# A change to a kernel

A Trainium2 kernel in raw Bass. Each change is traced through the code before it is run; then its result is given, and at the end why.

## The inputs

From the reference program:

~~~python
kernel_name = 'mk_vit_tower_d2_tok_img256_r4_dd1f3c'
~~~

The reference program's inputs, by name, type and shape:

~~~text
x: float32 [8, 3, 128, 128]
L0_tok_conv_w: float32 [64, 3, 16, 16]
L0_tok_conv_b: float32 [64]
L0_tok_ln_w: float32 [64]
L0_tok_ln_b: float32 [64]
L0_tok_qkv_w: float32 [192, 64]
L0_tok_qkv_b: float32 [192]
L0_tok_proj_w: float32 [64, 64]
L0_tok_proj_b: float32 [64]
L0_tok_ff_w1: float32 [256, 64]
L0_tok_ff_b1: float32 [256]
L0_tok_ff_w2: float32 [64, 256]
L0_tok_ff_b2: float32 [64]
L0_attn_Wq: float32 [64, 64]
L0_attn_bq: float32 [64]
L0_attn_Wk: float32 [64, 64]
L0_attn_bk: float32 [64]
L0_attn_Wv: float32 [64, 64]
L0_attn_bv: float32 [64]
L0_ffn_ln1_w: float32 [64]
L0_ffn_ln2_w: float32 [64]
L0_ffn_wq: float32 [64, 64]
L0_ffn_wk: float32 [32, 64]
L0_ffn_wv: float32 [32, 64]
L0_ffn_wo: float32 [64, 64]
L0_ffn_router_w: float32 [8, 64]
L0_ffn_w1: float32 [8, 170, 64]
L0_ffn_w2: float32 [8, 64, 170]
L0_ffn_w3: float32 [8, 170, 64]
L1_attn_Wqkv: float32 [192, 64]
L1_attn_ln1_g: float32 [64]
L1_attn_ln1_b: float32 [64]
L1_attn_W1: float32 [64, 64]
L1_attn_b1: float32 [64]
L1_attn_W2: float32 [64, 64]
L1_attn_b2: float32 [64]
L1_attn_ln2_g: float32 [64]
L1_attn_ln2_b: float32 [64]
L1_ffn_gate_w: float32 [64, 8]
L1_ffn_gate_b: float32 [8]
L1_ffn_w1: float32 [8, 64, 256]
L1_ffn_b1: float32 [8, 256]
L1_ffn_w2: float32 [8, 256, 64]
L1_ffn_b2: float32 [8, 64]
~~~

## The kernel

This version passes the check below. Parts that the changes do not touch are left out, as marked.

~~~python
from contextlib import ExitStack
import numpy as np
import concourse.bass as bass
from concourse import mybir
F32 = mybir.dt.float32
F32R = mybir.dt.float32r
BF16 = mybir.dt.bfloat16
U32 = mybir.dt.uint32
ALU = mybir.AluOpType
ACT = mybir.ActivationFunctionType
AX_X = mybir.AxisListType.X
P = 128
B, D, N = 8, 64, 64
T = B * N
NC = T // P
KC = 3 * 16 * 16 // P
HF = 256
NE = 8
HID = int(8 / 3 * D)
HC = -(-NE * HID // P)
HALF = T // 2
CAP = -(-5 * T // (4 * NE))
NEG = -1e30
NORMS = ["emb", "pre_attn", "pre_ffn", "rms", "pre_l1", "l1a", "l1b", "pre_moe"]
WARM0 = 12
RING = 4
LAG = 2
BY_POOL = [i % 4 != 3 for i in range(HC)]
FLOAT_MAX = float(np.finfo(np.float32).max)
INF_TO = 1e4
def layout(parts):
    at, n = {}, 0
    for name, width in parts:
        at[name] = (n, n + width)
        n += width
    return at, n
ROWS, ROWS_N = layout([("ln_w", D), ("ln_b", D), ("pe", D), ("ff_b2", D), ("ln1_g", D), ("ln1_b", D),
                       ("ln2_g", D), ("ln2_b", D)])
COLS, COLS_N = layout([("conv_b", 1), ("ff_b2", 1), ("ln1_w", 1), ("ln2_w", 1), ("moe_b1", 2 * NE)])
# ... lines 40 to 43 left out
CON, CON_N = layout([("ident", P), ("mask8", 8), ("vmask8", D), ("mask4", 4), ("vmask4", D), ("cos", N),
                     ("sin", N), ("causal", N), ("pair", P), ("bm", 72), ("iota8", NE), ("slots", CAP),
                     ("slotid", 1), ("expert", NE)])
def vit_tower(nc: bass.Bass, pat, wconv, rows, cols, w65, w64, ff2, f13, fw2, m1, m2, mb2, con, sel, tri, out):
    with ExitStack() as ctx:
        def sb(name, shape, dt=F32):
            return ctx.enter_context(nc.sbuf_tensor(name, shape, dt))
        def sem(name):
            return ctx.enter_context(nc.semaphore(name))
        ps = ctx.enter_context(nc.psum_tensor("ps", [P, 8, 512], F32))
        rows_s = sb("rows_s", [P, ROWS_N])
        cols_s = sb("cols_s", [P, COLS_N])
# ... lines 56 to 59 left out
        m2_s = sb("m2_s", [P, NE, 2, D])
        mb2_s = sb("mb2_s", [CAP, NE, D])
# ... lines 62 to 64 left out
        def row(name):
            return rows_s[:, ROWS[name][0]:ROWS[name][1]]
        def col(name, n=P):
            return cols_s[0:n, COLS[name][0]:COLS[name][1]]
        def w5(name):
            return w65_s[:, W65[name][0]:W65[name][1]]
        def w4(name):
            return w64_s[:, W64[name][0]:W64[name][1]]
        def con_(name, n=P):
            return con_s[0:n, CON[name][0]:CON[name][1]]
        ident = con_("ident")
        idle = sb("idle", [P, 512], BF16)
# ... lines 77 to 83 left out
        def stats_tiles(name):
            return sb(name + "_st", [P, NC, 6]), sb(name + "_mv", [P, NC, 2]), sb(name + "_ve", [P, NC, 2]), \
                sb(name + "_rs", [P, NC, 2])
        ln = {k: stats_tiles(k) for k in NORMS}
        yn = sb("yn", [P, NC, D])
        h0 = sb("h0", [P, NC, D])
# ... lines 90 to 139 left out
        lex1 = sb("lex1", [P, NC, 8])
        lsu1 = sb("lsu1", [P, NC])
        prob = sb("prob", [P, NC])
        oh1 = sb("oh1", [P, NC, 8])
        oh1b = sb("oh1b", [P, NC, 8], BF16)
        code = sb("code", [P, NC])
        with ExitStack() as first_stages:
            def early(name, shape, dt=F32):
                return first_stages.enter_context(nc.sbuf_tensor(name, shape, dt))
# ... lines 149 to 194 left out
        x7s = sb("x7s", [P, NC, 2, D], F32R)
        posn = sb("posn", [P, NC, 8])
        codt = sb("codt", [P, NC, 8])
        keep = sb("keep", [P, NC, 8])
        with ExitStack() as first_experts:
            def moe(name, shape, dt=F32):
                return first_experts.enter_context(nc.sbuf_tensor(name, shape, dt))
# ... lines 202 to 205 left out
        disp = sb("disp", [P, NC, NE, CAP], F32R)
        bufT = sb("bufT", [P, NE, CAP], F32R)
        codb = sb("codb", [CAP, T])
        combT = sb("combT", [CAP, NE, T], F32R)
        hid = sb("hid", [P, NE, 2, CAP])
        ybf = sb("ybf", [CAP, NE, D])
        ybs = sb("ybs", [CAP, NE, 2, D], F32R)
        yt1 = sb("yt1", [P, NC, D])
        yt2 = sb("yt2", [P, NC, D])
        yt3 = sb("yt3", [P, NC, D])
        finite = sb("finite", [P, NC, D], U32)
        above = sb("above", [P, NC, D])
        below = sb("below", [P, NC, D])
        ynum = sb("ynum", [P, NC, D])
        h6 = sb("h6", [P, NC, D])
        in_conv, in_pat, in_small, in_w, in_big = sem("in_conv"), [sem("in_pat0"), sem("in_pat1")], \
            sem("in_small"), sem("in_w"), sem("in_big")
        out_stored = sem("out_stored")
        dve_step, act_step, pool_step = sem("dve_step"), sem("act_step"), sem("pool_step")
        S = {}
        for name in """idle late_setup hgh hgl_pool hgl_dve setup mconst conv_ps conv_f conv_t h0 h0_ps h0T ff1a_ps g0
            ff2a_ps fT qk8_ps v8_ps k8 k8x v8 s8_ps s8 p8 pT8_ps pT8 o8_ps o8 o8T_ps o8T proj_ps h1 h1T_ps
            h1T ff1b_ps g1 ff2b_ps h2 n2 n2T_ps n2T aqk_ps av_ps aqk av sa_ps sa pa paT_ps paT oa_ps h3 r3
            r3T_ps r3T q4_ps k4_ps v4_ps q4bd k4x v4 s4_ps s4 p4 pT4_ps pT4 o4_ps o4 o4T_ps o4T wo_ps x4 fl
            flT_ps fs rt_ps lse lexp gpart gT_ps gT split a_ps b_ps gc_ps asil hgb moe_ps moeT moeTb_ps h4
            x5 x5T_ps x5T lq_ps lkv_ps eq ek phq phk kv_ps kv t5_ps y5 x1 x1T_ps x1T l1h_ps g5 l1y_ps y6 x7
            x7T_ps x7T g_ps lse1 lex1 oh1b cum_ps disp bufT_ps bufT code cod_ps codb combT hid_ps hid y_ps
# ... lines 233 to 235 left out
        def norm_count(name, h):
            return 2 * NORMS.index(name) + h + 1
        def half(h):
            return slice(h * HALF, (h + 1) * HALF)
        def chunks(h):
            return slice(2 * h, 2 * h + 2)
        def tok(c):
            return slice(c * P, (c + 1) * P)
        def bank(h, i):
            return ps[:, 4 * h + i, :]
        @block.sync
        def _(sp):
            sp.dma_start(wconv_s[:], wconv).then_inc(in_conv, 16)
            sp.dma_start(pat_s[:, :, half(0)], pat[:, :, half(0)]).then_inc(in_pat[0], 16)
            sp.dma_start(con_s[:], con).then_inc(in_small, 16)
            sp.dma_start(cols_s[:], cols).then_inc(in_small, 16)
            sp.dma_start(rows_s[:], rows).then_inc(in_small, 16)
            sp.dma_start(pat_s[:, :, half(1)], pat[:, :, half(1)]).then_inc(in_pat[1], 16)
            sp.dma_start(w65_s[:], w65).then_inc(in_w, 16)
            sp.dma_start(ff2_s[:], ff2).then_inc(in_w, 16)
            sp.dma_start(w64_s[:], w64).then_inc(in_w, 16)
            sp.dma_start(f13_s[:], f13).then_inc(in_big, 16)
            sp.dma_start(m1_s[:], m1).then_inc(in_big, 16)
            sp.dma_start(fw2_s[:], fw2).then_inc(in_big, 16)
            sp.dma_start(sel_f[:], sel).then_inc(in_big, 16)
            sp.dma_start(m2_s[:], m2).then_inc(in_big, 16)
            sp.dma_start(mb2_s[:], mb2).then_inc(in_big, 16)
            sp.dma_start(tri_f[:], tri).then_inc(in_big, 16)
            sp.wait_ge(S["h6"], 2)
            sp.dma_start(out.rearrange("(c p) d -> p c d", p=P), h6[:]).then_inc(out_stored, 16)
            sp.wait_ge(out_stored, 16)
        @block.gpsimd
        def _(pool):
            pool.memset(mhalf[:], -0.5).then_inc(S["mconst"], 1)
            pool.memset(q_bd[:], 0.0)
            pool.memset(q4_bd[:], 0.0).then_inc(S["setup"], 1)
            def rsqrt(name, n):
                for h in range(2):
                    pool.wait_ge(S["variance"], norm_count(name, h))
                    ve, rs = ln[name][2], ln[name][3]
                    pool.tensor_tensor(rs[:, chunks(h), 0:n], ve[:, chunks(h), 0:n],
                                       mhalf[:, 0:2 * n].rearrange("p (c n) -> p c n", n=n),
                                       ALU.pow).then_inc(S["rstd"], 1)
            pool.wait_ge(S["mconst"], 1)
            rsqrt("emb", 1)
            pool.wait_ge(in_big, 16 * 7)
            pool.tensor_copy(sel_s[:], sel_f[:])
            pool.tensor_copy(tri_s[:], tri_f[:]).then_inc(S["split"], 1)
            pool.wait_ge(S["split"], 3)
            for j in range(2):
                pool.tensor_tensor(f13l[:, j], f13_s[:, j], f13h[:, j], ALU.subtract)
            pool.tensor_tensor(fw2s[:, :, 1], fw2_s[:], fw2s[:, :, 0], ALU.subtract)
            pool.tensor_tensor(m1l[:], m1_s[:], m1h[:], ALU.subtract).then_inc(S["split"], 1)
            rsqrt("pre_attn", 1)
            rsqrt("pre_ffn", 2)
            rsqrt("rms", 1)
            for i in range(HC):
                if not BY_POOL[i]:
                    continue
                pool.wait_ge(S["hgh"], i + 1)
                if i >= RING:
                    pool.wait_ge(S["moe_ps"], i - RING + 1)
                pool.tensor_tensor(hgs[:, i % RING, 1], hgb[:, i % RING], hgs[:, i % RING, 0],
                                   ALU.subtract).then_inc(S["hgl_pool"], 1)
            pool.memset(v1[:], 0.0).then_inc(S["late_setup"], 1)
            for n, tile in enumerate((x1T, g5, x7T)):
                pool.wait_ge(S["late_setup"], n + 1)
                pool.memset(tile[D:D + 1, :], 1.0).then_inc(S["late_setup"], 1)
            pool.wait_ge(S["late_setup"], 4)
            rsqrt("pre_l1", 1)
            rsqrt("l1a", 1)
            rsqrt("l1b", 1)
            rsqrt("pre_moe", 1)
        @block.vector
        def _(dve):
            steps = [0]
            def link(ins):
                steps[0] += 1
                ins.then_inc(dve_step, 1)
                dve.wait_ge(dve_step, steps[0])
            def stats(name, src, h, eps):
                st, mv_, ve, _ = ln[name]
                for c in range(2 * h, 2 * h + 2):
                    last = dve.bn_stats(st[:, c, :], src[:, c - 2 * h, :])
                link(last)
                for c in range(2 * h, 2 * h + 2):
                    last = dve.bn_aggr(mv_[:, c, :], st[:, c, :])
                link(last)
                dve.tensor_scalar(ve[:, chunks(h), 0:1], mv_[:, chunks(h), 1:2], eps, None,
                                  ALU.add).then_inc(S["variance"], 1)
            def mean(name, c):
                return ln[name][1][:, c, 0:1]
            def rstd(name, c, i=0):
                return ln[name][3][:, c, i:i + 1]
            dve.memset(spare[:], 0.0)
            dve.memset(idle[:], 0.0).then_inc(S["idle"], 1)
            for tile in (h0T, fT, o8T):
                dve.memset(tile[D:D + 1, :], 1.0)
            dve.memset(v8[:, :, :, 16:18], 0.0)
            link(dve.memset(v4[:, :, :, 32:34], 0.0))
            for i in range(2):
                dve.memset(v8[i * N:(i + 1) * N, :, :, 16 + i:17 + i], 1.0)
                last = dve.memset(v4[i * N:(i + 1) * N, :, :, 32 + i:33 + i], 1.0)
            last.then_inc(S["setup"], 1)
            dve.wait_ge(in_small, 48)
            link(dve.tensor_tensor(lnb_pe[:], row("ln_b"), row("pe"), ALU.add))
            for h in range(2):
                dve.wait_ge(S["conv_t"], h + 1)
                stats("emb", bank(h, 1)[:, 0:P].rearrange("p (c d) -> p c d", c=2), h, 1e-5)
            for h in range(2):
# ... lines 346 to 351 left out
                for c in range(2 * h, 2 * h + 2):
                    last = dve.scalar_tensor_tensor(h0[:, c, :], yn[:, c, :], rstd("emb", c), lnb_pe[:], ALU.mult,
                                                    ALU.add)
                last.then_inc(S["h0"], 1)
            dve.wait_ge(in_big, 16 * 7)
            for j in range(2):
# ... lines 358 to 360 left out
            dve.tensor_copy(m1h[:], m1_s[:]).then_inc(S["split"], 1)
            dve.wait_ge(S["setup"], 2)
            for h in range(2):
                dve.wait_ge(S["qk8_ps"], h + 1)
# ... lines 365 to 375 left out
                dve.tensor_tensor(v8[:, 4 * h:4 * h + 4, :, 0:16],
                                  bank(h, 2)[:, 0:4 * D].rearrange("p (b g d) -> p b g d", b=4, g=4),
                                  con_("vmask8").rearrange("p (g d) -> p g d", g=4).unsqueeze(1)
                                  .to_broadcast([P, 4, 4, 16]), ALU.mult).then_inc(S["v8"], 1)
            for c in range(NC):
                h = c // 2
# ... lines 382 to 461 left out
            for h in range(2):
# ... lines 463 to 488 left out
                dve.tensor_tensor(v4[:, 4 * h:4 * h + 4, :, 0:32],
                                  bank(h, 2)[:, 0:4 * D].rearrange("p (b g d) -> p b g d", b=4, g=2),
                                  con_("vmask4").rearrange("p (g d) -> p g d", g=2).unsqueeze(1)
                                  .to_broadcast([P, 4, 2, 32]), ALU.mult).then_inc(S["v4"], 1)
            for c in range(NC):
                dve.wait_ge(S["s4_ps"], 2 * (c // 2) + 2)
# ... lines 495 to 497 left out
                dve.tensor_tensor(s4[:, c], s4[:, c], mx4[:, c, :].unsqueeze(2).to_broadcast([P, 4, N]),
                                  ALU.subtract).then_inc(S["s4"], 1)
            for c in range(NC):
                dve.wait_ge(S["o4_ps"], 2 * (c // 2) + 2)
                src = bank(c // 2, 1)[:, (c % 2) * 68:(c % 2 + 1) * 68].rearrange("p (g d) -> p g d", g=2)
                link(dve.reciprocal(ri4[:, c], src[:, :, 32:34]))
                dve.tensor_tensor(o4[:, c, :].rearrange("p (g i d) -> p g i d", g=2, i=2),
                                  src[:, :, 0:32].rearrange("p g (i d) -> p g i d", i=2),
                                  ri4[:, c].unsqueeze(3).to_broadcast([P, 2, 2, 16]), ALU.mult).then_inc(S["o4"], 1)
            for h in range(2):
                dve.wait_ge(S["wo_ps"], h + 1)
# ... lines 509 to 527 left out
            for h in range(2):
# ... lines 529 to 531 left out
                dve.tensor_tensor(fs[D:P, half(h)], flT[D:P, half(h)], fs[D:P, half(h)],
                                  ALU.subtract).then_inc(S["fs"], 1)
            dve.wait_ge(S["rt_ps"], 1)
            src = ps[:, 1, 0:NC * NE].rearrange("p (c e) -> p c e", c=NC)
            for c in range(NC):
                last = dve.max(top8[:, c, :], src[:, c, :])
            link(last)
            dve.tensor_tensor(lse[:], src, top8[:, :, 0:1].to_broadcast([P, NC, 8]), ALU.subtract).then_inc(S["lse"], 1)
            for c in range(NC):
                last = dve.max_index(topi[:, c, :], top8[:, c, :], src[:, c, :])
# ... lines 542 to 550 left out
            link(dve.tensor_reduce(wtot[:], wsel[:], AX_X, ALU.add))
            link(dve.scalar_tensor_tensor(wden[:], lsum[:], 1e-9, wtot[:], ALU.mult, ALU.add))
            link(dve.reciprocal(winv[:], wden[:]))
            link(dve.tensor_tensor(gat[:], wsel[:], winv[:].unsqueeze(2).to_broadcast([P, NC, 8]), ALU.mult))
            link(dve.tensor_copy(gpart[:, :, 0], gat[:]))
            dve.tensor_tensor(gpart[:, :, 1], gat[:], gpart[:, :, 0], ALU.subtract).then_inc(S["gpart"], 1)
            def second_part(i):
                if BY_POOL[i]:
                    return
                dve.wait_ge(S["hgh"], i + 1)
                if i >= RING:
                    dve.wait_ge(S["moe_ps"], i - RING + 1)
                dve.tensor_tensor(hgs[:, i % RING, 1], hgb[:, i % RING], hgs[:, i % RING, 0],
                                  ALU.subtract).then_inc(S["hgl_dve"], 1)
            for i in range(HC):
                dve.wait_ge(S["asil"], i + 1)
                dve.wait_ge(S["gc_ps"], i + 1)
                link(dve.tensor_tensor(asil[:, i % RING], asil[:, i % RING], ps[:, (1, 5)[i % 2], :], ALU.mult))
                dve.wait_ge(S["b_ps"], i + 1)
                if i >= RING:
                    dve.wait_ge(S["moe_ps"], i - RING + 1)
                dve.tensor_tensor(hgb[:, i % RING], asil[:, i % RING], ps[:, (3, 7)[i % 2], :],
                                  ALU.mult).then_inc(S["hgb"], 1)
                if i >= 1:
                    second_part(i - 1)
            second_part(HC - 1)
            for h in range(2):
                link(dve.tensor_tensor(hx[:, chunks(h)], h3[:, chunks(h)], x4[:, chunks(h)], ALU.add))
            for h in range(2):
                dve.wait_ge(S["moeTb_ps"], h + 1)
                src = bank(h, 1)[:, 0:2 * P].rearrange("p (c w d) -> p c w d", c=2, w=2)
                link(dve.tensor_tensor(h4a[:, chunks(h)], src[:, :, 0, :], hx[:, chunks(h)], ALU.add))
                link(dve.tensor_tensor(h4[:, chunks(h)], src[:, :, 1, :], h4a[:, chunks(h)], ALU.add))
                stats("pre_l1", h4[:, chunks(h)], h, 1e-5)
            for h in range(2):
# ... lines 586 to 589 left out
                last.then_inc(S["x5"], 1)
            dve.wait_ge(S["late_setup"], 1)
            for i in range(2):
                last = dve.memset(v1[i * N:(i + 1) * N, :, i, D:72], 1.0)
# ... lines 594 to 606 left out
            for h in range(2):
                dve.wait_ge(S["kv_ps"], h + 1)
                dve.tensor_tensor(kv[:, 4 * h:4 * h + 4],
                                  bank(h, 2)[0:D, 0:288].rearrange("p (b d) -> p b d", b=4),
                                  con_("bm", D).unsqueeze(1).to_broadcast([D, 4, 72]), ALU.mult).then_inc(S["kv"], 1)
            for h in range(2):
                cs = chunks(h)
# ... lines 614 to 661 left out
            for h in range(2):
# ... lines 663 to 668 left out
                dve.tensor_tensor(lse1[:, cs], src, top1[:, cs, 0:1].to_broadcast([P, 2, 8]),
                                  ALU.subtract).then_inc(S["lse1"], 1)
                for c in range(2):
                    last = dve.max_index(toi1[:, 2 * h + c, :], top1[:, 2 * h + c, :], src[:, c, :])
# ... lines 673 to 675 left out
                link(dve.tensor_tensor(oh1[:, cs], iota, tof1[:, cs, 0:1].to_broadcast([P, 2, 8]), ALU.is_equal))
                dve.tensor_copy(oh1b[:, cs], oh1[:, cs]).then_inc(S["oh1b"], 1)
            for h in range(2):
                cs = chunks(h)
                dve.wait_ge(S["cum_ps"], h + 1)
                link(dve.tensor_tensor(posn[:, cs], bank(h, 1)[:, 0:16].rearrange("p (c e) -> p c e", c=2),
                                       oh1[:, cs], ALU.mult))
                for c in range(2 * h, 2 * h + 2):
                    last = dve.tensor_tensor(disp[:, c], con_("slots").unsqueeze(1).to_broadcast([P, NE, CAP]),
                                             posn[:, c].unsqueeze(2).to_broadcast([P, NE, CAP]), ALU.is_equal)
                last.then_inc(S["disp"], 1)
                link(dve.tensor_scalar(keep[:, cs], posn[:, cs], float(CAP), None, ALU.is_le))
                link(dve.tensor_tensor(codt[:, cs], con_("expert").unsqueeze(1).to_broadcast([P, 2, 8]),
                                       posn[:, cs], ALU.add))
                link(dve.tensor_tensor(codt[:, cs], codt[:, cs], oh1[:, cs], ALU.mult))
                link(dve.tensor_tensor(codt[:, cs], codt[:, cs], keep[:, cs], ALU.mult))
                dve.tensor_reduce(code[:, cs], codt[:, cs], AX_X, ALU.add).then_inc(S["code"], 1)
                dve.wait_ge(S["lex1"], h + 1)
                link(dve.tensor_reduce(lsu1[:, cs], lex1[:, cs], AX_X, ALU.add))
                link(dve.reciprocal(prob[:, cs], lsu1[:, cs]))
            dve.wait_ge(S["cod_ps"], 1)
            link(dve.tensor_copy(codb[:], ps[0:CAP, 3, :]))
            for i in range(2):
                dve.wait_ge(S["bufT_ps"], i + 1)
                last = dve.tensor_copy(bufT[:, 4 * i:4 * i + 4],
                                       ps[:, (2, 6)[i], 0:320].rearrange("p (e s) -> p e s", e=4))
                last.then_inc(S["bufT"], 1)
            for e in range(NE):
                last = dve.tensor_scalar(combT[:, e], codb[:], con_("slotid", CAP), float(128 * e), ALU.subtract,
                                         ALU.is_equal)
            last.then_inc(S["combT"], 1)
            dve.wait_ge(S["y_ps"], 1)
            link(dve.tensor_tensor(ybf[:], ps[0:CAP, 5, :].rearrange("p (e d) -> p e d", e=NE), mb2_s[:], ALU.add))
            link(dve.tensor_copy(ybs[:, :, 0], ybf[:]))
            dve.tensor_tensor(ybs[:, :, 1], ybf[:], ybs[:, :, 0], ALU.subtract).then_inc(S["ybs"], 1)
            for h in range(2):
                cs = chunks(h)
                dve.wait_ge(S["comb_ps"], h + 1)
                src = ps[:, (1, 7)[h], 0:256].rearrange("p (c w d) -> p c w d", c=2, w=2)
                link(dve.tensor_copy(yt1[:, cs], src[:, :, 0, :]))
                link(dve.tensor_tensor(yt2[:, cs], src[:, :, 1, :], yt1[:, cs], ALU.add))
                link(dve.tensor_tensor(yt3[:, cs], yt2[:, cs], prob[:, cs].unsqueeze(2).to_broadcast([P, 2, D]),
                                       ALU.mult))
                dve.tensor_scalar(finite[:, cs], yt3[:, cs], 0.0, 0.0, ALU.mult, ALU.is_equal)
                dve.tensor_scalar(above[:, cs], yt3[:, cs], FLOAT_MAX, INF_TO, ALU.is_gt, ALU.mult)
                link(dve.tensor_scalar(below[:, cs], yt3[:, cs], -FLOAT_MAX, -INF_TO, ALU.is_lt, ALU.mult))
                link(dve.tensor_tensor(ynum[:, cs], above[:, cs], below[:, cs], ALU.add))
                link(dve.copy_predicated(ynum[:, cs], finite[:, cs], yt3[:, cs]))
                dve.tensor_tensor(h6[:, cs], ynum[:, cs], h5[:, cs], ALU.add).then_inc(S["h6"], 1)
        @block.scalar
        def _(act):
            def evac(dst, src, ready, n, done, bias=None):
                act.wait_ge(S[ready], n)
                if bias is None:
                    act.activation(dst, src, ACT.Copy).then_inc(S[done], 1)
                else:
                    act.activation(dst, src, ACT.Identity, bias=bias).then_inc(S[done], 1)
            def load_table(func):
                act.activation(spare[:, 1:2], spare[:, 0:1], func).then_inc(act_step, 1)
                loads[0] += 1
                act.wait_ge(act_step, loads[0])
            loads = [0]
            act.wait_ge(S["idle"], 1)
            load_table(ACT.Gelu_apprx_tanh)
            act.wait_ge(in_small, 48)
# ... lines 741 to 744 left out
            for h in range(2):
                act.wait_ge(S["ff1a_ps"], h + 1)
                act.activation(g0[:, :, half(h)], bank(h, 3).rearrange("p (j t) -> p j t", j=2),
                               ACT.Gelu_apprx_tanh).then_inc(S["g0"], 1)
            load_table(ACT.Exp)
            for h in range(2):
# ... lines 751 to 787 left out
            def silu(i):
                act.wait_ge(S["a_ps"], i + 1)
                if i >= RING:
                    act.wait_ge(S["hgb"], i - RING + 1)
                act.activation(asil[:, i % RING], ps[:, (0, 4)[i % 2], :], ACT.Silu).then_inc(S["asil"], 1)
            def first_part(i):
                act.wait_ge(S["hgb"], i + 1)
                act.activation(hgs[:, i % RING, 0], hgb[:, i % RING], ACT.Copy).then_inc(S["hgh"], 1)
            silu(0)
            silu(1)
# ... lines 798 to 804 left out
            load_table(ACT.Exp)
            act.wait_ge(S["moe_ps"], HC)
            for h in range(2):
                act.activation(moeT[:, half(h)], ps[:, 6, half(h)], ACT.Copy).then_inc(S["moeT"], 1)
            for h in range(2):
                evac(x5T[:, half(h)], bank(h, 3)[0:D, 0:HALF], "x5T_ps", h + 1, "x5T")
# ... lines 811 to 824 left out
            load_table(ACT.Exp)
            for h in range(2):
                evac(x7T[0:D, half(h)], bank(h, 3)[0:D, 0:HALF], "x7T_ps", h + 1, "x7T")
            for h in range(2):
                act.wait_ge(S["lse1"], h + 1)
                act.activation(lex1[:, chunks(h)], lse1[:, chunks(h)], ACT.Exp).then_inc(S["lex1"], 1)
            for e in range(NE):
                act.wait_ge(S["hid_ps"], e + 1)
                for j in range(2):
                    k = COLS["moe_b1"][0] + 2 * e + j
                    last = act.activation(hid[:, e, j], ps[:, (0, 4)[e % 2], j * CAP:(j + 1) * CAP], ACT.Relu,
                                          bias=cols_s[:, k:k + 1])
                last.then_inc(S["hid"], 1)
        @block.tensor
        def _(pe):
            def flip(dst, src, n=P):
                return pe.transpose(dst, src, con_s[0:n, 0:n])
            def keep_clock(n, b):
                for _ in range(n):
                    pe.matmul(ps[:, b, :], idle[:, 0:P], idle[:], start=True, stop=True)
            pe.wait_ge(S["idle"], 1)
            keep_clock(WARM0, 1)
            pe.wait_ge(in_conv, 16)
            for h in range(2):
                pe.wait_ge(in_pat[h], 16)
                for k in range(KC):
                    last = pe.matmul(bank(h, 0)[0:D, 0:HALF], wconv_s[:, k, :], pat_s[:, k, half(h)],
                                     start=(k == 0), stop=(k == KC - 1))
                last.then_inc(S["conv_ps"], 1)
            pe.wait_ge(in_small, 48)
            for h in range(2):
                pe.wait_ge(S["conv_f"], h + 1)
                for c in range(2):
                    last = flip(bank(h, 1)[:, c * D:(c + 1) * D], conv_f[:, tok(2 * h + c)], D)
                last.then_inc(S["conv_t"], 1)
            def rows_to_features(h, b, src, ready, done, need=None):
                pe.wait_ge(S[ready], need if need else h + 1)
                for c in range(2):
                    last = flip(bank(h, b)[0:D, tok(c)], src[:, 2 * h + c, :])
                last.then_inc(S[done], 1)
            for h in range(2):
                rows_to_features(h, 2, h0, "h0", "h0_ps")
            pe.wait_ge(in_w, 48)
            pe.wait_ge(S["setup"], 2)
            def ff1(h, src, ready, done):
                pe.wait_ge(S[ready], h + 1)
                for j in range(2):
                    last = pe.matmul(bank(h, 3)[:, j * HALF:(j + 1) * HALF], w5("ff1")[:, j * P:(j + 1) * P],
                                     src[:, half(h)], start=True, stop=True)
                last.then_inc(S[done], 1)
            for h in range(2):
                ff1(h, h0T, "h0T", "ff1a_ps")
            for h in range(2):
                pe.wait_ge(S["g0"], h + 1)
                for j in range(2):
                    last = pe.matmul(bank(h, 0)[0:D, 0:HALF], ff2_s[:, j, :], g0[:, j, half(h)],
# ... lines 881 to 1016 left out
            def up(i):
                if i >= 2:
                    pe.wait_ge(S["asil"], i - 1)
                    pe.wait_ge(S["hgb"], i - 1)
                for j, b, done in ((0, (0, 4)[i % 2], "a_ps"), (1, (3, 7)[i % 2], "b_ps")):
                    pe.matmul(ps[:, b, :], f13h[:, j, i * P:(i + 1) * P], fs[:], start=True, stop=False)
                    pe.matmul(ps[:, b, :], f13l[:, j, i * P:(i + 1) * P], fs[:], start=False,
                              stop=True).then_inc(S[done], 1)
            def gates(i):
                pe.matmul(ps[:, (1, 5)[i % 2], :], sel_s[:, i * P:(i + 1) * P], gT[:], start=True,
                          stop=True).then_inc(S["gc_ps"], 1)
# ... lines 1028 to 1033 left out
                                gpart[:, 2 * h + c].rearrange("p w e -> p (w e)").bitcast(F32))
                last.then_inc(S["gT_ps"], 1)
            pe.wait_ge(S["gT"], 2)
            gates(0)
            gates(1)
            def down(i):
                if BY_POOL[i]:
                    pe.wait_ge(S["hgl_pool"], sum(BY_POOL[:i + 1]))
                else:
                    pe.wait_ge(S["hgl_dve"], i + 1 - sum(BY_POOL[:i + 1]))
                both = fw2s[:, i].rearrange("p w d -> p (w d)")
                pe.matmul(ps[:, 6, :], both, hgs[:, i % RING, 0], start=(i == 0), stop=False)
                pe.matmul(ps[:, 6, :], both, hgs[:, i % RING, 1], start=False,
                          stop=(i == HC - 1)).then_inc(S["moe_ps"], 1)
            for i in range(2, HC + LAG):
                if i < HC:
# ... lines 1050 to 1074 left out
            for h in range(2):
# ... lines 1076 to 1081 left out
                last.then_inc(S["t5_ps"], 1)
            pe.wait_ge(S["late_setup"], 4)
            for h in range(2):
                rows_to_features(h, 0, x1, "x1", "x1T_ps")
# ... lines 1086 to 1105 left out
                for c in range(2 * h, 2 * h + 2):
                    dst = bank(h, 1)[:, (c % 2) * NE:(c % 2 + 1) * NE]
                    for c0 in range(c):
                        pe.matmul(dst, tri_s[:, 1, :], oh1b[:, c0], start=(c0 == 0), stop=False)
                    last = pe.matmul(dst, tri_s[:, 0, :], oh1b[:, c], start=(c == 0), stop=True)
                last.then_inc(S["cum_ps"], 1)
            pe.wait_ge(S["disp"], 2)
            for i in range(2):
                for c in range(NC):
                    last = pe.matmul(ps[:, (2, 6)[i], 0:320], x7s[:, c].rearrange("p w d -> p (w d)"),
                                     disp[:, c, 4 * i:4 * i + 4].rearrange("p e s -> p (e s)"),
                                     start=(c == 0), stop=(c == NC - 1))
                last.then_inc(S["bufT_ps"], 1)
            pe.wait_ge(S["code"], 2)
            for c in range(NC):
                last = pe.matmul(ps[0:CAP, 3, tok(c)], code[:, c:c + 1].to_broadcast([P, CAP]), ident,
                                 start=True, stop=True)
            last.then_inc(S["cod_ps"], 1)
            for e in range(NE):
                pe.wait_ge(S["bufT"], e // 4 + 1)
                if e >= 2:
                    pe.wait_ge(S["hid"], e - 1)
                for j in range(2):
                    dst = ps[:, (0, 4)[e % 2], j * CAP:(j + 1) * CAP]
                    pe.matmul(dst, m1h[:, e, j * P:(j + 1) * P], bufT[:, e], start=True, stop=False)
                    last = pe.matmul(dst, m1l[:, e, j * P:(j + 1) * P], bufT[:, e], start=False, stop=True)
                last.then_inc(S["hid_ps"], 1)
            for e in range(NE):
                pe.wait_ge(S["hid"], e + 1)
                for j in range(2):
                    last = pe.matmul(ps[0:CAP, 5, e * D:(e + 1) * D], hid[:, e, j], m2_s[:, e, j, :],
                                     start=(j == 0), stop=(j == 1))
            last.then_inc(S["y_ps"], 1)
            pe.wait_ge(S["combT"], 1)
            pe.wait_ge(S["ybs"], 1)
            for h in range(2):
                for c in range(2):
                    for e in range(NE):
                        last = pe.matmul(ps[:, (1, 7)[h], c * P:(c + 1) * P], combT[:, e, tok(2 * h + c)],
                                         ybs[:, e].rearrange("p w d -> p (w d)"), start=(e == 0), stop=(e == NE - 1))
                last.then_inc(S["comb_ps"], 1)
def constants():
    f = np.float32
    con = np.zeros((P, CON_N), f)
    def put(name, a):
        a = np.asarray(a, f)
        con[:a.shape[0], CON[name][0]:CON[name][1]] = a
# ... lines 1153 to 1171 left out
    put("iota8", np.tile(np.arange(NE), (P, 1)))
    put("slots", np.tile(np.arange(1, CAP + 1), (P, 1)))
    put("slotid", np.arange(1, P + 1)[:, None])
    put("expert", np.tile(128 * np.arange(NE) + 0, (P, 1)))
    expert = np.minimum(np.arange(HC * P) // HID, NE - 1)
    sel = np.tile(expert[None] == np.arange(NE)[:, None], (2, 1)).astype(f)
# ... lines 1178 to 1182 left out
    return con, sel, tri, np.tile(pe, (2, 1))
def kernel(**inputs):
# ... lines 1185 to 1191 left out
    def bcast(v):
        return np.broadcast_to(v[None], (P, D))
# ... lines 1194 to 1196 left out
    cols = np.concatenate([np.tile(a["L0_tok_conv_b"], 2)[:, None], np.tile(a["L0_tok_ff_b2"], 2)[:, None],
                           np.tile(a["L0_ffn_ln1_w"], 2)[:, None], np.tile(a["L0_ffn_ln2_w"], 2)[:, None],
                           a["L1_ffn_b1"].reshape(NE * 2, P).T], 1)
    def with_bias(w, b):
        return np.concatenate([w, b[None]], 0)
# ... lines 1202 to 1221 left out
    def stacked(w):
        w = np.pad(w.reshape(NE * HID, D).T, ((0, 0), (0, pad)))
        return np.concatenate([w, w], 0)
# ... lines 1225 to 1227 left out
    m1 = np.tile(a["L1_ffn_w1"].transpose(1, 0, 2), (2, 1, 1))
# ... lines 1229 to 1234 left out
    for name, v in sent.items():
        v = np.ascontiguousarray(v)
        arrays[f"in_{name}"] = v
        args[name] = nc.dram_tensor(f"in_{name}", v.shape, mybir.dt.from_np(v.dtype), kind="ExternalInput").ap()
    args["out"] = nc.dram_tensor("out_0", (T, D), F32, kind="ExternalOutput").ap()
# ... lines 1240 to 1243 left out
~~~

## The check

Each version is built for the chip and then run in the instruction-level simulator with its race detector on. The run must end, and the outputs must be finite and agree with the reference within bounds. A version can fail by a data race, a semaphore race, a deadlock, NaN or inf, wrong values, a read of memory that it has not written, or a refusal by the build. The simulator fills memory that was never written with NaN and refuses most reads of bytes that still belong to an earlier tile.

## Change 1, to the kernel above

~~~diff
--- before.py
+++ after.py
@@ -21,11 +21,11 @@
 HALF = T // 2
 CAP = -(-5 * T // (4 * NE))
 NEG = -1e30
+COMB_DVE = (1, 3, 5, 7)
 NORMS = ["emb", "pre_attn", "pre_ffn", "rms", "pre_l1", "l1a", "l1b", "pre_moe"]
 WARM0 = 12
-RING = 4
-LAG = 2
-BY_POOL = [i % 4 != 3 for i in range(HC)]
+RING = 5
+LAG = 5
 FLOAT_MAX = float(np.finfo(np.float32).max)
 INF_TO = 1e4
 def layout(parts):
@@ -210,9 +210,8 @@
         hid = sb("hid", [P, NE, 2, CAP])
         ybf = sb("ybf", [CAP, NE, D])
         ybs = sb("ybs", [CAP, NE, 2, D], F32R)
-        yt1 = sb("yt1", [P, NC, D])
-        yt2 = sb("yt2", [P, NC, D])
-        yt3 = sb("yt3", [P, NC, D])
+        ylow = sb("ylow", [P, NC, D])
+        y7 = sb("y7", [P, NC, D])
         finite = sb("finite", [P, NC, D], U32)
         above = sb("above", [P, NC, D])
         below = sb("below", [P, NC, D])
@@ -223,7 +222,7 @@
         out_stored = sem("out_stored")
         dve_step, act_step, pool_step = sem("dve_step"), sem("act_step"), sem("pool_step")
         S = {}
-        for name in """idle late_setup hgh hgl_pool hgl_dve setup mconst conv_ps conv_f conv_t h0 h0_ps h0T ff1a_ps g0
+        for name in """hid_dve combT_pool prob ylow idle late_setup hgh hgl setup mconst conv_ps conv_f conv_t h0 h0_ps h0T ff1a_ps g0
             ff2a_ps fT qk8_ps v8_ps k8 k8x v8 s8_ps s8 p8 pT8_ps pT8 o8_ps o8 o8T_ps o8T proj_ps h1 h1T_ps
             h1T ff1b_ps g1 ff2b_ps h2 n2 n2T_ps n2T aqk_ps av_ps aqk av sa_ps sa pa paT_ps paT oa_ps h3 r3
             r3T_ps r3T q4_ps k4_ps v4_ps q4bd k4x v4 s4_ps s4 p4 pT4_ps pT4 o4_ps o4 o4T_ps o4T wo_ps x4 fl
@@ -261,9 +260,11 @@
             sp.dma_start(m2_s[:], m2).then_inc(in_big, 16)
             sp.dma_start(mb2_s[:], mb2).then_inc(in_big, 16)
             sp.dma_start(tri_f[:], tri).then_inc(in_big, 16)
-            sp.wait_ge(S["h6"], 2)
-            sp.dma_start(out.rearrange("(c p) d -> p c d", p=P), h6[:]).then_inc(out_stored, 16)
-            sp.wait_ge(out_stored, 16)
+            for h in range(2):
+                sp.wait_ge(S["h6"], h + 1)
+                sp.dma_start(out.rearrange("(c p) d -> p c d", p=P)[:, chunks(h)], h6[:, chunks(h)]).then_inc(
+                    out_stored, 16)
+            sp.wait_ge(out_stored, 32)
         @block.gpsimd
         def _(pool):
             pool.memset(mhalf[:], -0.5).then_inc(S["mconst"], 1)
@@ -290,13 +291,11 @@
             rsqrt("pre_ffn", 2)
             rsqrt("rms", 1)
             for i in range(HC):
-                if not BY_POOL[i]:
-                    continue
                 pool.wait_ge(S["hgh"], i + 1)
                 if i >= RING:
                     pool.wait_ge(S["moe_ps"], i - RING + 1)
                 pool.tensor_tensor(hgs[:, i % RING, 1], hgb[:, i % RING], hgs[:, i % RING, 0],
-                                   ALU.subtract).then_inc(S["hgl_pool"], 1)
+                                   ALU.subtract).then_inc(S["hgl"], 1)
             pool.memset(v1[:], 0.0).then_inc(S["late_setup"], 1)
             for n, tile in enumerate((x1T, g5, x7T)):
                 pool.wait_ge(S["late_setup"], n + 1)
@@ -306,6 +305,11 @@
             rsqrt("l1a", 1)
             rsqrt("l1b", 1)
             rsqrt("pre_moe", 1)
+            pool.wait_ge(S["codb"], 1)
+            for e in range(NE):
+                if e not in COMB_DVE:
+                    pool.tensor_scalar(combT[:, e], codb[:], con_("slotid", CAP), float(128 * e), ALU.subtract,
+                                       ALU.is_equal).then_inc(S["combT_pool"], 1)
         @block.vector
         def _(dve):
             steps = [0]
@@ -554,14 +558,6 @@
             link(dve.tensor_tensor(gat[:], wsel[:], winv[:].unsqueeze(2).to_broadcast([P, NC, 8]), ALU.mult))
             link(dve.tensor_copy(gpart[:, :, 0], gat[:]))
             dve.tensor_tensor(gpart[:, :, 1], gat[:], gpart[:, :, 0], ALU.subtract).then_inc(S["gpart"], 1)
-            def second_part(i):
-                if BY_POOL[i]:
-                    return
-                dve.wait_ge(S["hgh"], i + 1)
-                if i >= RING:
-                    dve.wait_ge(S["moe_ps"], i - RING + 1)
-                dve.tensor_tensor(hgs[:, i % RING, 1], hgb[:, i % RING], hgs[:, i % RING, 0],
-                                  ALU.subtract).then_inc(S["hgl_dve"], 1)
             for i in range(HC):
                 dve.wait_ge(S["asil"], i + 1)
                 dve.wait_ge(S["gc_ps"], i + 1)
@@ -571,9 +567,6 @@
                     dve.wait_ge(S["moe_ps"], i - RING + 1)
                 dve.tensor_tensor(hgb[:, i % RING], asil[:, i % RING], ps[:, (3, 7)[i % 2], :],
                                   ALU.mult).then_inc(S["hgb"], 1)
-                if i >= 1:
-                    second_part(i - 1)
-            second_part(HC - 1)
             for h in range(2):
                 link(dve.tensor_tensor(hx[:, chunks(h)], h3[:, chunks(h)], x4[:, chunks(h)], ALU.add))
             for h in range(2):
@@ -681,46 +674,52 @@
                 link(dve.tensor_tensor(posn[:, cs], bank(h, 1)[:, 0:16].rearrange("p (c e) -> p c e", c=2),
                                        oh1[:, cs], ALU.mult))
                 for c in range(2 * h, 2 * h + 2):
-                    last = dve.tensor_tensor(disp[:, c], con_("slots").unsqueeze(1).to_broadcast([P, NE, CAP]),
-                                             posn[:, c].unsqueeze(2).to_broadcast([P, NE, CAP]), ALU.is_equal)
-                last.then_inc(S["disp"], 1)
-                link(dve.tensor_scalar(keep[:, cs], posn[:, cs], float(CAP), None, ALU.is_le))
-                link(dve.tensor_tensor(codt[:, cs], con_("expert").unsqueeze(1).to_broadcast([P, 2, 8]),
-                                       posn[:, cs], ALU.add))
-                link(dve.tensor_tensor(codt[:, cs], codt[:, cs], oh1[:, cs], ALU.mult))
-                link(dve.tensor_tensor(codt[:, cs], codt[:, cs], keep[:, cs], ALU.mult))
-                dve.tensor_reduce(code[:, cs], codt[:, cs], AX_X, ALU.add).then_inc(S["code"], 1)
-                dve.wait_ge(S["lex1"], h + 1)
-                link(dve.tensor_reduce(lsu1[:, cs], lex1[:, cs], AX_X, ALU.add))
-                link(dve.reciprocal(prob[:, cs], lsu1[:, cs]))
+                    dve.tensor_tensor(disp[:, c], con_("slots").unsqueeze(1).to_broadcast([P, NE, CAP]),
+                                      posn[:, c].unsqueeze(2).to_broadcast([P, NE, CAP]),
+                                      ALU.is_equal).then_inc(S["disp"], 1)
+            dve.tensor_scalar(keep[:], posn[:], float(CAP), None, ALU.is_le)
+            link(dve.tensor_tensor(codt[:], con_("expert").unsqueeze(1).to_broadcast([P, NC, 8]), posn[:], ALU.add))
+            link(dve.tensor_tensor(keep[:], keep[:], oh1[:], ALU.mult))
+            link(dve.tensor_tensor(codt[:], codt[:], keep[:], ALU.mult))
+            dve.tensor_reduce(code[:], codt[:], AX_X, ALU.add).then_inc(S["code"], 1)
+            dve.wait_ge(S["lex1"], 2)
+            link(dve.tensor_reduce(lsu1[:], lex1[:], AX_X, ALU.add))
+            dve.reciprocal(prob[:], lsu1[:]).then_inc(S["prob"], 1)
             dve.wait_ge(S["cod_ps"], 1)
-            link(dve.tensor_copy(codb[:], ps[0:CAP, 3, :]))
+            dve.tensor_copy(codb[:], ps[0:CAP, 3, :]).then_inc(S["codb"], 1)
+            dve.wait_ge(S["codb"], 1)
+            def slot_columns(eng, e):
+                return eng.tensor_scalar(combT[:, e], codb[:], con_("slotid", CAP), float(128 * e), ALU.subtract,
+                                         ALU.is_equal)
+            def hidden(e):
+                dve.wait_ge(S["hid_ps"], e + 1)
+                k = COLS["moe_b1"][0] + 2 * e + 1
+                dve.tensor_scalar(hid[:, e, 1], ps[:, (2, 6)[e % 2], 0:CAP], cols_s[:, k:k + 1], 0.0, ALU.add,
+                                  ALU.max).then_inc(S["hid_dve"], 1)
+            for e in range(NE):
+                hidden(e)
+                if e in COMB_DVE:
+                    slot_columns(dve, e).then_inc(S["combT"], 1)
             for i in range(2):
-                dve.wait_ge(S["bufT_ps"], i + 1)
-                last = dve.tensor_copy(bufT[:, 4 * i:4 * i + 4],
-                                       ps[:, (2, 6)[i], 0:320].rearrange("p (e s) -> p e s", e=4))
-                last.then_inc(S["bufT"], 1)
-            for e in range(NE):
-                last = dve.tensor_scalar(combT[:, e], codb[:], con_("slotid", CAP), float(128 * e), ALU.subtract,
-                                         ALU.is_equal)
-            last.then_inc(S["combT"], 1)
-            dve.wait_ge(S["y_ps"], 1)
-            link(dve.tensor_tensor(ybf[:], ps[0:CAP, 5, :].rearrange("p (e d) -> p e d", e=NE), mb2_s[:], ALU.add))
-            link(dve.tensor_copy(ybs[:, :, 0], ybf[:]))
-            dve.tensor_tensor(ybs[:, :, 1], ybf[:], ybs[:, :, 0], ALU.subtract).then_inc(S["ybs"], 1)
+                es = slice(4 * i, 4 * i + 4)
+                dve.wait_ge(S["y_ps"], i + 1)
+                link(dve.tensor_tensor(ybf[:, es], ps[0:CAP, (5, 3)[i], 0:4 * D].rearrange("p (e d) -> p e d", e=4),
+                                       mb2_s[:, es], ALU.add))
+                link(dve.tensor_copy(ybs[:, es, 0], ybf[:, es]))
+                dve.tensor_tensor(ybs[:, es, 1], ybf[:, es], ybs[:, es, 0], ALU.subtract).then_inc(S["ybs"], 1)
             for h in range(2):
                 cs = chunks(h)
-                dve.wait_ge(S["comb_ps"], h + 1)
-                src = ps[:, (1, 7)[h], 0:256].rearrange("p (c w d) -> p c w d", c=2, w=2)
-                link(dve.tensor_copy(yt1[:, cs], src[:, :, 0, :]))
-                link(dve.tensor_tensor(yt2[:, cs], src[:, :, 1, :], yt1[:, cs], ALU.add))
-                link(dve.tensor_tensor(yt3[:, cs], yt2[:, cs], prob[:, cs].unsqueeze(2).to_broadcast([P, 2, D]),
-                                       ALU.mult))
-                dve.tensor_scalar(finite[:, cs], yt3[:, cs], 0.0, 0.0, ALU.mult, ALU.is_equal)
-                dve.tensor_scalar(above[:, cs], yt3[:, cs], FLOAT_MAX, INF_TO, ALU.is_gt, ALU.mult)
-                link(dve.tensor_scalar(below[:, cs], yt3[:, cs], -FLOAT_MAX, -INF_TO, ALU.is_lt, ALU.mult))
+                dve.wait_ge(S["ylow"], h + 1)
+                for c in range(2):
+                    last = dve.scalar_tensor_tensor(y7[:, 2 * h + c], ps[:, (1, 7)[h], c * P:c * P + D],
+                                                    prob[:, 2 * h + c:2 * h + c + 1], ylow[:, 2 * h + c], ALU.mult,
+                                                    ALU.add)
+                link(last)
+                dve.tensor_scalar(finite[:, cs], y7[:, cs], 0.0, 0.0, ALU.mult, ALU.is_equal)
+                dve.tensor_scalar(above[:, cs], y7[:, cs], FLOAT_MAX, INF_TO, ALU.is_gt, ALU.mult)
+                link(dve.tensor_scalar(below[:, cs], y7[:, cs], -FLOAT_MAX, -INF_TO, ALU.is_lt, ALU.mult))
                 link(dve.tensor_tensor(ynum[:, cs], above[:, cs], below[:, cs], ALU.add))
-                link(dve.copy_predicated(ynum[:, cs], finite[:, cs], yt3[:, cs]))
+                link(dve.copy_predicated(ynum[:, cs], finite[:, cs], y7[:, cs]))
                 dve.tensor_tensor(h6[:, cs], ynum[:, cs], h5[:, cs], ALU.add).then_inc(S["h6"], 1)
         @block.scalar
         def _(act):
@@ -828,13 +827,22 @@
             for h in range(2):
                 act.wait_ge(S["lse1"], h + 1)
                 act.activation(lex1[:, chunks(h)], lse1[:, chunks(h)], ACT.Exp).then_inc(S["lex1"], 1)
+            for i in range(2):
+                act.wait_ge(S["bufT_ps"], i + 1)
+                act.activation(bufT[:, 4 * i:4 * i + 4], ps[:, (2, 6)[i], 0:4 * CAP].rearrange("p (e s) -> p e s", e=4),
+                               ACT.Copy).then_inc(S["bufT"], 1)
             for e in range(NE):
                 act.wait_ge(S["hid_ps"], e + 1)
-                for j in range(2):
-                    k = COLS["moe_b1"][0] + 2 * e + j
-                    last = act.activation(hid[:, e, j], ps[:, (0, 4)[e % 2], j * CAP:(j + 1) * CAP], ACT.Relu,
-                                          bias=cols_s[:, k:k + 1])
-                last.then_inc(S["hid"], 1)
+                k = COLS["moe_b1"][0] + 2 * e
+                act.activation(hid[:, e, 0], ps[:, (0, 4)[e % 2], 0:CAP], ACT.Relu,
+                               bias=cols_s[:, k:k + 1]).then_inc(S["hid"], 1)
+            act.wait_ge(S["prob"], 1)
+            for h in range(2):
+                act.wait_ge(S["comb_ps"], h + 1)
+                for c in range(2):
+                    last = act.activation(ylow[:, 2 * h + c], ps[:, (1, 7)[h], c * P + D:(c + 1) * P], ACT.Copy,
+                                          scale=prob[:, 2 * h + c:2 * h + c + 1])
+                last.then_inc(S["ylow"], 1)
         @block.tensor
         def _(pe):
             def flip(dst, src, n=P):
@@ -1037,10 +1045,7 @@
             gates(0)
             gates(1)
             def down(i):
-                if BY_POOL[i]:
-                    pe.wait_ge(S["hgl_pool"], sum(BY_POOL[:i + 1]))
-                else:
-                    pe.wait_ge(S["hgl_dve"], i + 1 - sum(BY_POOL[:i + 1]))
+                pe.wait_ge(S["hgl"], i + 1)
                 both = fw2s[:, i].rearrange("p w d -> p (w d)")
                 pe.matmul(ps[:, 6, :], both, hgs[:, i % RING, 0], start=(i == 0), stop=False)
                 pe.matmul(ps[:, 6, :], both, hgs[:, i % RING, 1], start=False,
@@ -1109,35 +1114,44 @@
                         pe.matmul(dst, tri_s[:, 1, :], oh1b[:, c0], start=(c0 == 0), stop=False)
                     last = pe.matmul(dst, tri_s[:, 0, :], oh1b[:, c], start=(c == 0), stop=True)
                 last.then_inc(S["cum_ps"], 1)
-            pe.wait_ge(S["disp"], 2)
-            for i in range(2):
-                for c in range(NC):
-                    last = pe.matmul(ps[:, (2, 6)[i], 0:320], x7s[:, c].rearrange("p w d -> p (w d)"),
+            for c in range(NC):
+                pe.wait_ge(S["disp"], c + 1)
+                for i in range(2):
+                    last = pe.matmul(ps[:, (2, 6)[i], 0:4 * CAP], x7s[:, c].rearrange("p w d -> p (w d)"),
                                      disp[:, c, 4 * i:4 * i + 4].rearrange("p e s -> p (e s)"),
                                      start=(c == 0), stop=(c == NC - 1))
-                last.then_inc(S["bufT_ps"], 1)
-            pe.wait_ge(S["code"], 2)
+                    if c == NC - 1:
+                        last.then_inc(S["bufT_ps"], 1)
+            pe.wait_ge(S["code"], 1)
             for c in range(NC):
                 last = pe.matmul(ps[0:CAP, 3, tok(c)], code[:, c:c + 1].to_broadcast([P, CAP]), ident,
                                  start=True, stop=True)
             last.then_inc(S["cod_ps"], 1)
+            def outputs(e):
+                pe.wait_ge(S["hid"], e + 1)
+                pe.wait_ge(S["hid_dve"], e + 1)
+                for j in range(2):
+                    last = pe.matmul(ps[0:CAP, (5, 3)[e // 4], (e % 4) * D:(e % 4 + 1) * D], hid[:, e, j],
+                                     m2_s[:, e, j, :], start=(j == 0), stop=(j == 1))
+                if e % 4 == 3:
+                    last.then_inc(S["y_ps"], 1)
             for e in range(NE):
-                pe.wait_ge(S["bufT"], e // 4 + 1)
+                pe.wait_ge(S["bufT"], 2 if e else 1)
                 if e >= 2:
                     pe.wait_ge(S["hid"], e - 1)
+                    pe.wait_ge(S["hid_dve"], e - 1)
                 for j in range(2):
-                    dst = ps[:, (0, 4)[e % 2], j * CAP:(j + 1) * CAP]
+                    dst = ps[:, ((0, 4), (2, 6))[j][e % 2], 0:CAP]
                     pe.matmul(dst, m1h[:, e, j * P:(j + 1) * P], bufT[:, e], start=True, stop=False)
                     last = pe.matmul(dst, m1l[:, e, j * P:(j + 1) * P], bufT[:, e], start=False, stop=True)
                 last.then_inc(S["hid_ps"], 1)
-            for e in range(NE):
-                pe.wait_ge(S["hid"], e + 1)
-                for j in range(2):
-                    last = pe.matmul(ps[0:CAP, 5, e * D:(e + 1) * D], hid[:, e, j], m2_s[:, e, j, :],
-                                     start=(j == 0), stop=(j == 1))
-            last.then_inc(S["y_ps"], 1)
-            pe.wait_ge(S["combT"], 1)
-            pe.wait_ge(S["ybs"], 1)
+                if e >= 2:
+                    outputs(e - 2)
+            outputs(NE - 2)
+            outputs(NE - 1)
+            pe.wait_ge(S["combT"], len(COMB_DVE))
+            pe.wait_ge(S["combT_pool"], NE - len(COMB_DVE))
+            pe.wait_ge(S["ybs"], 2)
             for h in range(2):
                 for c in range(2):
                     for e in range(NE):
~~~

### Trace

1. Hunks in order.
 - Constants: `COMB_DVE` is added, `RING = 5`, `LAG = 5`, `BY_POOL` removed.
 - Buffers: yt1, yt2, yt3 become ylow and y7.
 - Semaphores: hid_dve, combT_pool, prob, ylow, hgl added; hgl_pool and hgl_dve removed.
 - sync: the store is split in halves, `out_stored` reaches 32.
 - gpsimd: it takes all 11 low parts and four combT columns.
 - vector: second_part is dropped, disp signals per chunk, code is computed once, half of hid is added, y is split over banks 5 and 3, and the tail is rewritten.
 - scalar: bufT evacuation, hid j=0, ylow.
 - tensor: down waits hgl; bufT loops are swapped; hid goes to banks 0/4 and 2/6; outputs are interleaved.

2. Ring of five: can a slot be overwritten early? HID = 170, so HC = ceil(1360/128) = 11. For i=5, slot 0: DVE waits `S["moe_ps"]` >= 1, so down(0) is complete. down(0) waited hgl >= 1, so GpSimd has read hgb slot 0, and first_part(0) had read it earlier. The hgs slot 0 is written by first_part(5) only after hgb 6, which implies down(0). asil slot 0 is rewritten by silu(5) after hgb >= 1. For i=10, moe_ps >= 6 means down(5), the last user of slot 0. All three rings are covered.

3. Does LAG = RING = 5 deadlock? up(i) waits asil and hgb >= i-1, meaning trip i-2 is done. hgb(i-2) needs down(i-7), which belongs to PE trip i-2, already issued. hgb(i) needs up(i) and down(i-5), both of trip i. down(i-5) needs hgl >= i-4, from GpSimd after hgh, itself after hgb(i-5). Middle trip i=7: down(2) needs hgl >= 3, with no dependence on hgb(7). Last trip 15: down(10) needs hgl >= 11, and GpSimd now makes all eleven. No cycle exists in the printed functions.

4. The loop `for i in range(2, HC + LAG)` has its body partly left out (from line 1050). If down(i - LAG) is guarded by i >= LAG, the first call is down(0) at i=5. The call is unseen; this stays an unknown rather than a finding.

5. Space: each extra ring slot costs 2 KiB in asil, 2 in hgb and 4 in hgs if they are shaped by RING; their declarations are left out. If they sit in the `first_experts` stack, the tiles declared after it reuse those addresses: disp 10240, bufT 2560, codb 2048, combT 16384, hid 5120, ybf 2048, ybs 4096 plus seven tiles of 1024 bytes come to 49664. Five slots need 40960, so growth may be absorbed. The full total cannot be formed.

6. Reused addresses: the first disp write follows DVE waits on moeTb_ps and later PE results, all after down(10), so old hgs and hgb accesses are complete. combT on GpSimd follows codb, which carries the same history.

7. disp per chunk: `pe.wait_ge(S["disp"], c + 1)` meets four increments from one engine. At c=0 PE writes banks 2 and 6 while DVE may still read posn in bank 5. The banks differ. The earlier kv reads of banks 2 and 6 precede disp on DVE. Each bank holds one accumulation group, with start at c=0 and stop at c=3, so interleaving i does not clear the other's bits.

8. code path: keep is not linked, yet the following codt is, and DVE is strict FIFO, as the Trainium skill's PSUM page says. Does that prove keep finished writing before `keep[:]*oh1`? The VectorE page says one intervening DVE op removes the same-engine stale read, and a wait on the later codt stands between as well. Value: (128e + pos) * oh1 * keep, as before. One increment, and PE waits `S["code"], 1`. This holds.

9. prob and codb: reciprocal increments prob for ScalarE. codb is written, increments `S["codb"]`, and DVE waits for it before reading. GpSimd waits the same count. The con_s slotid column was loaded under in_small; DVE waited 48 before, so the codb wait carries that order to GpSimd. The operands are SBUF only, so GpSimd's lack of PSUM access does not matter.

10. bufT now from ScalarE: 4*CAP = 320 with CAP = 80. e=0 waits bufT >= 1, then writes bank 0 and bank 2, the latter just evacuated. e=1 waits 2, then writes 4 and 6. Could e=0 j=1 hit bank 6 while ScalarE reads it? The index `((0, 4), (2, 6))[1][0]` is 2, so no. Every older reader of 0 and 4 precedes disp on DVE.

11. hid: e=2 rewrites banks 0 and 2 after hid >= 1 and hid_dve >= 1, hence both readers of e=0 are done. e=7 waits 6 of each, covering e=5. DVE computes max(x + b, 0) with column 2e+1, the same as Relu for j=1; pointer scalar in SBUF and one PSUM input are legal. outputs(e) waits both counters at e+1, covering both halves of `hid[:, e]`.

12. Bank 3 for e=4..7: codb is read from it on DVE before hidden(0), and outputs(4) waits hid_dve >= 5, so that read is over. y_ps rises at e=3 and e=7; DVE reads bank 5 after 1 and bank 3 after 2. DVE finishes all hidden calls first and those need no y_ps, so no cycle. Columns are (e%4)*64, matching 0:256.

13. combT: DVE increments four times (1,3,5,7), GpSimd four times (0,2,4,6); PE waits 4 and 4, and ybs 2. Every column is written before it is read.

14. Tail: ScalarE reads columns 64..127 of each chunk in bank 1 (h=0) after comb_ps 1 while PE writes bank 7. DVE waits `S["ylow"], h + 1` before reading the same bank, so no collision. y7 = high*prob + low*prob equals (high+low)*prob up to rounding. prob has a completed write: DVE's codb wait is on a later instruction. scalar_tensor_tensor has one PSUM tensor. A [128,1] pointer scale for an ACTIVATE is stated by the ScalarE page; Copy's special operand handling is not detailed there, leaving small doubt.

15. Store: h6 half 0 is read by DMA while DVE writes half 1, disjoint chunks. Only the full 32 is waited on, so sharing the semaphore does no harm.

16. Removed names: hgl_pool, hgl_dve and BY_POOL have no printed users left; yt1 to yt3 likewise. Three more semaphores net is modest against the 256 on the core, of which some are reserved.

17. Weighing: no printed line yields a race, cycle or wrong value. The riskiest new access is the reuse of banks 2 and 6 for the second hidden half, closed by `pe.wait_ge(S["bufT"], 2 if e else 1)` together with the hid_dve wait. Residual doubts are the unseen down call under the larger LAG, the space total, and Copy with a pointer scale. The forecast is a pass.

Verdict before the run: it passes the check (chance of passing: 82 in 100).

### Result

The version passed the check.

## Why change 1 passed

A near version failed with a data race:

~~~text
PsumBankConflict: PSUM bank conflict (core 0): PE WRITE(ps) and the earlier Activation READ(ps) both use PSUM bank 6, partitions 0-31, and nothing orders them: the earlier instruction is Activation instruction #91 and engine PE is only synchronized with Activation instructions through #90.
Prior Instruction I-1054 : ACT Activation wait:S[bufT_ps]>=2 out=[dt.float32r@bufT_set+320:[[640, 128], [1, 320]]] in=[dt.float32@ps_set+3072:[[4096, 128], [1, 320]], 0, 1, 0] func=ActivationFunctionType.Copy  update:S[bufT]++1
[cut]
~~~

From that version to this one:

~~~diff
--- before.py
+++ after.py
@@ -1137,5 +1137,5 @@
                     last.then_inc(S["y_ps"], 1)
             for e in range(NE):
-                pe.wait_ge(S["bufT"], e // 4 + 1)
+                pe.wait_ge(S["bufT"], 2 if e else 1)
                 if e >= 2:
                     pe.wait_ge(S["hid"], e - 1)
~~~

The easiest place to break is the second hidden half. `dst = ps[:, ((0, 4), (2, 6))[j][e % 2], 0:CAP]` puts it in banks 2 and 6, the same banks that ScalarE drains into `bufT`. Expert 0 writes banks 0 and 2; expert 1 writes 4 and 6. `pe.wait_ge(S["bufT"], 2 if e else 1)` makes expert 0 wait for the bank 2 drain and expert 1 for the bank 6 drain too.

The near version waited `e // 4 + 1`, which is 1 for e = 1. Its message names the ScalarE Copy that waits `S[bufT_ps]>=2` and reads offset 3072, which is 6 times 512, bank 6. PE was synchronized only through Activation #90, likely the first drain, while the read is #91. The PE instruction is cut; likely it is expert 1's j = 1 matmul. From e = 2, `S["hid"]` at e - 1 follows both drains in ScalarE's queue, so e = 1 is the exposed trip.

The rule, no two engines on one bank and quadrant without order, is in the message and the Trainium skill's PSUM page. In the starting kernel `e // 4 + 1` was safe because hidden results used banks 0 and 4 only.

The trace in hindsight. The forecast was right. Step 10 decided it ("e=1 waits 2, then writes 4 and 6"), and step 17 named the same line as the riskiest.

Step 7 is false in "DVE may still read posn in bank 5": `posn` is an SBUF tile, and what DVE reads in bank 5 is the `cum_ps` result from which it forms `posn`. The conclusion about different banks stands.

Steps 4 and 5 rested on left-out lines, the `down` call and the ring declarations. Step 10's "Every older reader of 0 and 4" did too, since the reader of `x1T_ps` is not printed. The pass settles, in the build and the simulator, the doubts about that call, the space and Copy with a pointer `scale`; it settles nothing about a run on the chip.

To carry over. When a matmul output moves into PSUM banks that another engine is still draining, check for each loop trip which bank it writes and that its wait counts that bank's own drain, not just the drain of the operand it reads.
